# A change to a kernel

A Trainium2 kernel in Tile. Each change is traced through the code before it is run; then its result is given, and at the end why.

## The inputs

From the reference program:

~~~python
kernel_name = 'mk_gnn_resnorm_d1_gnn_r16_466f2a'
~~~

The reference program's inputs, by name, type and shape:

~~~text
x: float32 [3125, 128]
src: int32 [100000]
dst: int32 [100000]
edge_type_5: int32 [100000]
L0_gnn_W_Q: float32 [5, 8, 128, 16]
L0_gnn_W_K: float32 [5, 8, 128, 16]
L0_gnn_W_V: float32 [5, 8, 128, 16]
L0_gnn_attn_bias: float32 [5, 8]
L0_gnn_out_proj_w: float32 [128, 128]
L0_gnn_out_proj_b: float32 [128]
L0_gnn_ln_gamma: float32 [128]
L0_gnn_ln_beta: float32 [128]
~~~

## The kernel

This version passes the check below. Parts that the changes do not touch are left out, as marked.

~~~python
from contextlib import ExitStack
import concourse.bass as bass
import concourse.tile as tile
from concourse import mybir
from concourse._compat import with_exitstack
from concourse.masks import make_identity
F32 = mybir.dt.float32
BF16 = mybir.dt.bfloat16
I32 = mybir.dt.int32
AF = mybir.ActivationFunctionType
ALU = mybir.AluOpType
AX = mybir.AxisListType
PSUM = bass.MemoryType.PSUM
DRAM = bass.MemoryType.DRAM
P = 128
N = 3125
NT = 25
NP = NT * P
R = 5
HEADS = 8
HD = 16
H = 128
E = 100000
C = 782
# ... lines 25 to 27 left out
KVW = 2 * H
SW = H + 2 * HEADS
J = 34
# ... lines 31 to 34 left out
GE = 512
T = GE // P
NGR = -(-E // GE)
HG = 99
HR = NGR - HG
G3 = 3
STEPS = [G3] * ((NGR - 4) // G3) + [2, 2]
NST = len(STEPS)
G0 = [sum(STEPS[:k]) for k in range(NST + 1)]
AT = [(k, i) for k in range(NST) for i in range(STEPS[k])]
WN = 25
WR = WN * R
RH = 3
QN = 8
QR = QN * R
NTILE = -(-E // P)
LANES = R * HEADS
L3 = G3 * LANES
SEG = 64
WIDE = GE + 2 * SEG
MW = WIDE + 1
# ... lines 56 to 64 stand in the diff
    ctx: ExitStack,
    tc: tile.TileContext,
    x: bass.AP,
    src: bass.AP,
    dst: bass.AP,
    edge_type: bass.AP,
    w_q: bass.AP,
    w_k: bass.AP,
    w_v: bass.AP,
    attn_bias: bass.AP,
    out_w: bass.AP,
    out_b: bass.AP,
    gamma: bass.AP,
    beta: bass.AP,
    out: bass.AP,
):
    nc = tc.nc
    flag = ctx.enter_context(tc.tile_pool(name="flag", bufs=1))
# ... lines 83 to 93 left out
assert G0[-1] == NGR
# ... lines 95 to 98 left out
def full_at(b):
    last = P * E // N * (b + 1) + slack(b + 1)
    return -(-min(E, last) // GE) - 1 if b < NT - 1 else NGR - 1
def tiles_of(g):
    return -(-min(GE, E - g * GE) // P)
def block_of(g):
    return min(
        b for b in range(NT)
        if b == NT - 1 or P * E // N * (b + 1) - slack(b + 1) >= min(E, (g + 1) * GE)
    )
def windowed_path(
    tc, n_bad_i, x, src, dst, edge_type, w_q, w_k, w_v, attn_bias, out_w, out_b, gamma, beta, out
):
    nc = tc.nc
    ctx = ExitStack()
    const = ctx.enter_context(tc.tile_pool(name="const", bufs=1))
    dram = ctx.enter_context(tc.tile_pool(name="dram", bufs=1, space=DRAM))
    kv_d = dram.tile([((NT - 1) * P + 64) * R, KVW], F32, name="kv_d")
    q_d = dram.tile([NP * R * 3, H], BF16, name="q_d")
    key_d = dram.tile([NGR, GE], BF16, name="key_d")
    msk_d = dram.tile([NGR, MW], BF16, name="msk_d")
    def keep(name, shape, dt=F32):
        return const.tile(shape, dt, name=name)
# ... lines 122 to 128 stand in the diff
    out_wT = keep("out_wT", [P, H])
    gamma_t = keep("gamma_t", [P, H])
    beta_t = keep("beta_t", [P, H])
# ... lines 132 to 141 stand in the diff
    pps = pre.enter_context(tc.tile_pool(name="pps", bufs=1, space=PSUM))
    work = pre.enter_context(tc.tile_pool(name="work", bufs=2))
    ident = keep("ident", [P, P])
    make_identity(nc, ident)
    full = (NT - 1) * P
    xn = keep("xn", [P, NT, H])
    nc.vector.memset(xn[:, NT - 1, :], 0.0)
    fr = load.tile([1, NGR * T], I32, name="fr")
    nc.vector.memset(fr[:, NTILE:], 0)
    wn = load.tile([2 * R * HEADS, H * HD], F32, name="wn")
    wnq = load.tile([R * HEADS, H * HD], F32, name="wnq")
    def load_x(c0, c1):
        nc.sync.dma_start(
            xn[:, c0:c1, :], x[c0 * P : c1 * P].rearrange("(i p) h -> p i h", p=P)
        )
    for s, a in enumerate((w_k, w_v)):
# ... lines 158 to 161 left out
    with nc.allow_non_contiguous_dma(reason="one element of each group"):
        nc.sync.dma_start(
            fr[:, : NTILE - 1],
            dst[: (NTILE - 1) * P].rearrange("(o g i) -> o g i", o=1, i=P)[:, :, 0],
        )
        nc.sync.dma_start(
            fr[:, NTILE - 1 : NTILE],
            dst[(NTILE - 1) * P : (NTILE - 1) * P + 1].rearrange("(o g) -> o g", o=1),
        )
    load_x(4, 10)
    def load_rows(name, a, pad):
        t = load.tile([HG, 2, GE], I32, name=name)
        nc.vector.memset(t[:, 1, :], pad)
        nc.sync.dma_start(t[:, 0, :], a[: HG * GE].rearrange("(g i) -> g i", i=GE))
        nc.sync.dma_start(
            t[: HR - 1, 1, :], a[HG * GE : (NGR - 1) * GE].rearrange("(g i) -> g i", i=GE)
        )
        rest = E - (NGR - 1) * GE
        nc.gpsimd.dma_start(
            t[HR - 1 : HR, 1, :rest], a[(NGR - 1) * GE :].rearrange("(g i) -> g i", g=1)
        )
        return t
    mid = SEG + 1
    dst_w = load.tile([HG, 2, mid + GE + SEG], I32, name="dst_w")
    nc.vector.memset(dst_w[:, 1, :], FAR)
    nc.vector.memset(dst_w[:, 0, :mid], -1)
    def rows_of(first, n):
        return bass.AP(
            tensor=dst.tensor, offset=dst.offset + first * GE - mid, ap=[[GE, n], [1, mid + GE + SEG]]
        )
    nc.sync.dma_start(dst_w[1:HG, 0, :], rows_of(1, HG - 1))
    nc.sync.dma_start(dst_w[: HR - 1, 1, :], rows_of(HG, HR - 1))
# ... lines 194 to 196 left out
    rest = E - (NGR - 1) * GE
# ... lines 198 to 251 left out
        (nc.scalar.copy if b in (1, 3) else nc.vector.tensor_copy)(xT, tp)
# ... lines 253 to 340 left out
        for n, (c0, c1) in enumerate(((0, 4), (4, 8), (8, 10))):
# ... lines 342 to 355 left out
    near = load.tile([HG, 2, T], F32, name="near")
    typr = load.tile([HG, 2, GE], F32, name="typr")
    def keys_a():
        nc.vector.tensor_copy(base, dst_r[:, :, 0])
        basef = load.tile([HG, 2], F32, name="basef")
        nc.vector.tensor_copy(basef, base)
        for s in range(2):
            nc.vector.tensor_scalar(
                keyr[:, s, :], dst_r[:, s, :], basef[:, s : s + 1], float(R),
                op0=ALU.subtract, op1=ALU.mult,
            )
        nc.vector.tensor_copy(near, keyr[:, :, ::P])
    def to_rows(rows, t):
        nc.scalar.dma_start(rows[:HG, :], t[:, 0])
        for p0, p1 in ((0, HR - 1), (HR - 1, HR)):
            nc.scalar.dma_start(rows[HG + p0 : HG + p1, :], t[p0:p1, 1])
    def keys_b():
        nc.vector.tensor_tensor(keyr, keyr, typ_r, op=ALU.add)
        keyb = load.tile([HG, 2, GE], BF16, name="keyb")
        nc.vector.tensor_tensor(
            keyb.rearrange("g s (t i) -> g (s t) i", i=P),
            keyr.rearrange("g s (t i) -> g (s t) i", i=P),
            near.rearrange("g s t -> g (s t)")[:, :, None].to_broadcast([HG, 2 * T, P]),
            op=ALU.subtract,
        )
        to_rows(key_d, keyb)
    def keys_c():
        nc.vector.scalar_tensor_tensor(
            kvrow.rearrange("g s i -> g (s i)"), src_r.rearrange("g s i -> g (s i)"), float(R),
            typ_r.rearrange("g s i -> g (s i)"), op0=ALU.mult, op1=ALU.add,
        )
        nc.scalar.copy(typr, typ_r)
    msk = load.tile([HG, 2, MW], BF16, name="msk")
    def masks_a():
        nc.vector.memset(msk[:, :, WIDE:], -BIG)
        nc.vector.tensor_tensor(
            msk[:, :, :WIDE], dst_w[:, :, :WIDE], dst_w[:, :, 1 : WIDE + 1], op=ALU.not_equal
# ... lines 393 to 395 left out
        to_rows(msk_d, msk)
    def along(a, s, put):
        ep = pps.tile([P, T, HG], F32, name="ep", tag="wp", bufs=2)
        for t in range(T):
            nc.tensor.transpose(ep[:, t, :], a[:, s, t * P : (t + 1) * P], ident[:HG, :HG])
        n = HR if s else HG
        put(ep[:, :, :n], slice(s * HG, s * HG + n), n)
    def put_idx(ep, g, n):
        nc.vector.tensor_copy(idx[:, :, g], ep)
    def put_key(ep, g, n):
        nc.scalar.mul(nkey[:, :, g], ep, -1.0)
    def turn_types(s):
        ep = pps.tile([P, T, HG], F32, name="ep", tag="wp", bufs=2)
        for t in range(T):
# ... lines 410 to 426 stand in the diff
            srt[:, :, : GE - 1], dst_r[:, :, : GE - 1], dst_r[:, :, 1:], op=ALU.is_gt
        )
    def count_rows():
        nc.vector.tensor_reduce(vio[:HG, 0:1], srt[:, :, : GE - 1], AX.XY, ALU.add)
    def short_rows():
        nc.vector.tensor_tensor(
            srt[:, :, : GE - SEG], dst_r[:, :, : GE - SEG], dst_r[:, :, SEG:], op=ALU.is_equal
        )
    def count_short():
        nc.vector.tensor_reduce(vio[:HG, 1:2], srt[:, :, : GE - SEG], AX.XY, ALU.add)
    lrf = load.tile([1, 2, NGR], F32, name="lrf")
    def wide_ends():
        nc.vector.tensor_copy(lrf[:, 0, :], lr)
        nc.vector.tensor_tensor(lrf[:, 1, :], lrf[:, 0, :], frf, op=ALU.subtract)
        nc.vector.tensor_scalar(
            lrf[:, 1, :], lrf[:, 1, :], float(WN - 1), None, op0=ALU.is_gt, op1=ALU.add,
            accum_out=vio[0:1, 2:3],
        )
    def counted(col, a, b, op):
        n = a.shape[-1]
        nc.vector.tensor_tensor(lrf[:, 1, :n], a, b, op=op)
        nc.vector.tensor_reduce(vio[0:1, col : col + 1], lrf[:, 1, :n], AX.X, ALU.add)
    def sorted_ends():
        counted(3, lrf[:, 0, : NGR - 1], frf[:, 1:], ALU.is_gt)
# ... lines 451 to 454 left out
    def short_tiles():
        spans = load.tile([HG, 2, T], F32, name="spans")
# ... lines 457 to 459 left out
        nc.vector.tensor_scalar(
            spans, spans, float(QN - 1), None, op0=ALU.is_gt, op1=ALU.add,
            accum_out=vio[:HG, 6:7],
        )
        last = load.tile([1, 1], F32, name="last")
        nc.vector.tensor_tensor(
            last, lr[:, NGR - 1 :], fr[:, NTILE - 1 : NTILE], op=ALU.subtract
        )
        nc.vector.tensor_scalar(
            vio[0:1, 7:8], last, float(QN - 1), None, op0=ALU.is_gt
        )
    def checks():
        vp = pps.tile([P, 8], F32, name="vp", tag="tr", bufs=2)
        nc.tensor.matmul(vp, ones, vio, start=True, stop=True)
        nc.vector.tensor_reduce(vio[:, 0:1], vp, AX.X, ALU.add)
        nc.vector.tensor_scalar_add(n_bad_i, vio[0:1, 0:1], -float(PADS + 1))
# ... lines 476 to 509 left out
    for b in range(NT):
        if b + 4 < NT:
            xT[b + 4] = turn(b + 4)
        table(b, xT.pop(b))
        for f in side.get(b, ()):
            f()
    types(1, (3, 4))()
    def store_rows(b, q3):
        nc.sync.dma_start(
            q_d[b * P * R * 3 : (b + 1) * P * R * 3, :].rearrange("(p c) h -> p (c h)", c=3 * R),
            q3.rearrange("p r s h -> p (r s h)"),
        )
    first_q = 4
    live = {}
    def groups(k):
        return range(G0[k], G0[k + 1]) if 0 <= k < NST else ()
    def starts(table, a, b, engine):
        _, at = nc.values_load_multi_w_load_instructions(
            table[0:1, a:b],
            engines=[engine],
            min_val=0,
            max_val=(N - 1) * (R * 3 if table is first15 else 1),
            skip_runtime_bounds_check_because="destinations are nodes",
        )
# ... lines 534 to 553 stand in the diff
        nc.tensor.transpose(tp, xn[:, b, :], ident)
        made["xt", b] = xt = work.tile([P, P], F32, name="xT", bufs=6)
        nc.scalar.copy(xt, tp)
        made["q3", b] = work.tile([P, R, 3, H], BF16, name="q3", bufs=3)
    def product_q(b, c0, c1):
        n_ = c1 - c0
        pr = pps.tile([P, 4, H], F32, name="pr", tag="pr", bufs=4)
        nc.tensor.matmul(pr[:, :n_], made["xt", b], wq[:, c0:c1, :], start=True, stop=True)
        made["pr", b, c0] = pr[:, :n_]
        nc.scalar.copy(made["q3", b][:, c0:c1, 0, :], pr[:, :n_])
    def parts_q(b, c0, c1):
        pr, q3 = made["pr", b, c0], made["q3", b][:, c0:c1]
        nc.vector.tensor_tensor(pr, pr, q3[:, :, 0, :], op=ALU.subtract)
        nc.scalar.copy(q3[:, :, 1, :], pr)
        nc.vector.tensor_tensor(q3[:, :, 2, :], pr, q3[:, :, 1, :], op=ALU.subtract)
    halves = [(b, c0, c1) for b in range(first_q) for c0, c1 in ((0, RH), (RH, R))]
    fetch_keys(0)
    fetch_keys(1)
    turned_q(0)
    turned_q(1)
    for n, (b, c0, c1) in enumerate(halves):
        product_q(b, c0, c1)
        if c0 and b + 2 < first_q:
            turned_q(b + 2)
        for h in halves[max(n - 1, 0) : n] + (halves[-1:] if n == len(halves) - 1 else []):
            parts_q(*h)
            if h[1]:
                store_rows(h[0], made["q3", h[0]])
    count_short()
# ... lines 583 to 598 stand in the diff
        live["tp", b] = tp
    def turned(b):
        live["xT", b] = xT = flow.tile([P, P], F32, name="xTq", bufs=1)
        nc.scalar.copy(xT, live.pop(("tp", b)))
    def queries(b, c0, c1):
        if c0 == 0:
            live["q3", b] = flow.tile([P, R, 3, H], BF16, name="q3", bufs=1)
        pr = ps.tile([P, c1 - c0, H], F32, name="prq", tag="fin")
        nc.tensor.matmul(pr, live["xT", b], wq[:, c0:c1, :], start=True, stop=True)
        live["pr", b, c0] = pr, live["q3", b][:, c0:c1], c1 - c0
    def first_part(b, c0):
        pr, q3, n = live["pr", b, c0]
        nc.scalar.copy(q3[:, :, 0, :], pr)
    def remainder(b, c0):
        pr, q3, n = live.pop(("pr", b, c0))
        nc.vector.tensor_tensor(pr, pr, q3[:, :, 0, :], op=ALU.subtract)
        live["rem", b, c0] = pr, q3
    def second_part(b, c0):
        rem, q3 = live["rem", b, c0]
        nc.scalar.copy(q3[:, :, 1, :], rem)
    def third_part(b, c0):
        rem, q3 = live.pop(("rem", b, c0))
        nc.vector.tensor_tensor(q3[:, :, 2, :], rem, q3[:, :, 1, :], op=ALU.subtract)
    def store_q(b):
        live.pop(("xT", b))
        store_rows(b, live.pop(("q3", b)))
    def fetch_masks(k):
        n = len(groups(k))
        live["mk", k] = mk = flow.tile([L3, MW], BF16, name="mk", bufs=3)
        rows = msk_d[G0[k] : G0[k] + n]
        nc.sync.dma_start(
            mk[: n * LANES, :],
# ... lines 631 to 703 stand in the diff
            ident[p : p + w, p : p + w],
        )
# ... lines 706 to 716 stand in the diff
        nc.scalar.copy(ls[:n], live["lt", k][:n, 2 * SEG : 2 * SEG + GE])
        live["ls", k] = ls
    def scans(k):
        n = len(groups(k)) * LANES
        mk, lt = live.pop(("mk", k)), live["lt", k][:n, SEG : SEG + WIDE]
        nc.vector.tensor_tensor_scan(
            lt, mk[:n, :WIDE], lt, -BIG, op0=ALU.add, op1=ALU.max
        )
        nc.vector.tensor_tensor_scan(
            lt[:, ::-1], mk[:n, WIDE:0:-1], lt[:, ::-1], -BIG, op0=ALU.add, op1=ALU.max
        )
    def less_max(k):
        n = len(groups(k)) * LANES
        lt, ls = live.pop(("lt", k)), live["ls", k]
        nc.vector.scalar_tensor_tensor(
            ls[:n], lt[:n, 2 * SEG : 2 * SEG + GE], floor[:n], ls[:n],
            op0=ALU.max, op1=ALU.subtract,
        )
    def exps(k):
# ... lines 736 to 762 stand in the diff
        at = flow.tile([P, T, WR], F32, name="at", bufs=5)
        n = tiles_of(g)
        for t in range(n):
            nc.scalar.activation(
                at[:, t, :], row_at[:, :WR], AF.Abs, bias=nkey[:, t, g : g + 1], scale=1.0
            )
        nc.scalar.activation(at[:, :n], at[:, :n], AF.Relu, bias=1.0, scale=-1.0)
# ... lines 770 to 776 stand in the diff
        at, wv = live.pop(("at", g)), live["wv", k]
        end = tiles_of(g) - 1
        for t in range(end + 1):
            if g and t == end:
# ... lines 781 to 791 stand in the diff
    def total(k):
        return live["both", k][:, : G3 * PW].rearrange("p (g c) -> p g c", g=G3)
    def norm(k):
        n, pp = len(groups(k)), total(k)
        tot = live["both", k][:, G3 * PW :].rearrange("p (g c) -> p g c", g=G3)[:WR, :n]
        nc.vector.tensor_scalar_add(tot, pp[:WR, :n, H:PW], 1e-12)
        den = flow.tile([WR, G3, HEADS], F32, name="den", bufs=1)[:, :n]
        nc.vector.reciprocal(den, tot)
        o5 = flow.tile([WR, G3, H], F32, name="o5")
        nc.vector.tensor_tensor(
            o5[:, :n].rearrange("p g (k d) -> p g k d", d=HD),
            pp[:WR, :n, :H].rearrange("p g (k d) -> p g k d", d=HD),
            den[:, :, :, None].to_broadcast([WR, n, HEADS, HD]),
            op=ALU.mult,
        )
        live["o5", k] = o5
        live.pop(("both", k))
    def relations(k):
        o5 = live.pop(("o5", k))
        live["nodes", k] = nodes = ps.tile([P, G3, WN], F32, name="nodes", tag="fin")
        for i, g in enumerate(groups(k)):
            nc.tensor.matmul(nodes[:, i], o5[:, i], rsum[:WR], start=True, stop=True)
    def by_node(k):
        for i, f in enumerate(starts(first, G0[k], G0[k + 1], ACTE)):
            nc.scalar.copy(oT[:, bass.ds(f, WN)], live["nodes", k][:, i])
    def project(b, tag="fin"):
        n = min(P, N - b * P)
        pj = ps.tile([P, H], F32, name="pj", tag=tag)
        nc.tensor.matmul(pj[:n], oT[:, b * P : b * P + n], out_wT, start=True, stop=False)
        nc.tensor.matmul(pj[:n], ones[0:1, :n], lift, start=False, stop=True)
        live["pj", b] = pj
    def pair():
        return flow.tile([P, 2, nc.vector.BN_AGGR_DIM], F32, name="mv", bufs=4)
    def moments(mv, h, n):
        stats = flow.tile([P, nc.vector.BN_STATS_DIM], F32, name="stats")
# ... lines 827 to 835 left out
    def residual(b):
        n = min(P, N - b * P)
        xb = xn[:, b, :]
        h = flow.tile([P, H], F32, name="h", bufs=3)
        nc.vector.tensor_tensor(h[:n], live.pop(("pj", b))[:n], xb[:n], op=ALU.add)
        moments(live["mv", b][:, 0, :], h[:n], n)
        live["h", b] = h
    def roots(b, c0=0, c1=2):
        sd = flow.tile([P, 2], F32, name="sd")
        nc.scalar.activation(
            sd[:, c0:c1], live["mv", b][:, c0:c1, 1], AF.Sqrt, bias=eps_t, scale=1.0
        )
        live["sd", b] = sd, c0, c1
    def norms(b):
        sd, c0, c1 = live.pop(("sd", b))
        mv = live["mv", b]
        nc.vector.reciprocal(sd[:, c0:c1], sd[:, c0:c1])
        if b < NT and c0 == 0:
            n = min(P, N - b * P)
            h = live.pop(("h", b))
            nc.vector.scalar_tensor_tensor(
                h[:n], h[:n], mv[:n, 0, 0:1], gamma_t[:n], op0=ALU.subtract, op1=ALU.mult
            )
            y = flow.tile([P, H], F32, name="y")
            nc.vector.scalar_tensor_tensor(
                y[:n], h[:n], sd[:n, 0:1], xn[:n, b, :], op0=ALU.mult, op1=ALU.add
            )
            if ("mv", b + 1) not in live:
                live["mv", b + 1] = pair()
                nc.vector.memset(live["mv", b + 1], 0.0)
            nxt = live["mv", b + 1]
            moments(nxt[:, 1, :], y[:n], n)
            live["y", b] = y
        if b and c1 == 2:
            n = min(P, N - (b - 1) * P)
            z = flow.tile([P, H], F32, name="z")
            nc.vector.tensor_scalar(
                z[:n], live.pop(("y", b - 1))[:n], mv[:n, 1, 0:1], sd[:n, 1:2],
                op0=ALU.subtract, op1=ALU.mult,
            )
            live["z", b - 1] = z
# ... lines 877 to 901 stand in the diff
    fetch_keys(2)
    fetch_rows(2)
    def take(k):
# ... lines 905 to 1065 stand in the diff
    store_z(rest[0])
    roots(NT, 1, 2)
    norms(NT)
    store_z(rest[1])
    ctx.close()
@with_exitstack
def general_path(
    ctx: ExitStack,
    tc: tile.TileContext,
    x: bass.AP,
    src: bass.AP,
    dst: bass.AP,
    edge_type: bass.AP,
    w_q: bass.AP,
    w_k: bass.AP,
    w_v: bass.AP,
    attn_bias: bass.AP,
    out_w: bass.AP,
    out_b: bass.AP,
    gamma: bass.AP,
    beta: bass.AP,
    out: bass.AP,
):
    nc = tc.nc
    const = ctx.enter_context(tc.tile_pool(name="const", bufs=1))
    dram = ctx.enter_context(tc.tile_pool(name="dram", bufs=1, space=DRAM))
    ps = ctx.enter_context(tc.tile_pool(name="ps", bufs=1, space=PSUM))
    q_tab = dram.tile([NROW + 1, QW], F32, name="q_tab")
    kv_tab = dram.tile([NROW + 1, KVW], F32, name="kv_tab")
# ... lines 1095 to 1097 left out
    edges = ctx.enter_context(tc.tile_pool(name="edges", bufs=1))
# ... lines 1099 to 1104 left out
    load = load_ctx.enter_context(tc.tile_pool(name="load", bufs=1))
    def load_edges(name, a, pad):
# ... lines 1107 to 1111 left out
        rest = E - 127 * C
        nc.sync.dma_start(t[127:128, :rest], a[127 * C : E].rearrange("(p c) -> p c", p=1))
# ... lines 1114 to 1138 left out
    before = const.tile([P, P], F32, name="before")
    nc.vector.tensor_scalar(before, step_i, 0.0, None, op0=ALU.is_gt)
# ... lines 1141 to 1155 left out
    def scatter(table, group):
        for j in range(C):
            st = nc.gpsimd.indirect_dma_start(
                out=table[:, :],
                out_offset=bass.IndirectOffsetOnAxis(ap=pos_i[:, j : j + 1], axis=0),
                in_=pay[:, j, :],
                in_offset=None,
# ... lines 1163 to 1171 left out
    def rank_by_digit(n_values):
# ... lines 1173 to 1175 left out
        with tc.For_i(0, n_values, 1):
            nc.vector.tensor_scalar(here, digit, value, None, op0=ALU.is_equal)
            nc.vector.tensor_tensor_scan(run, ones_c, here, 0.0, op0=ALU.mult, op1=ALU.add)
            both = ps.tile([P, 2], F32, name="small", tag="small", bufs=2)
# ... lines 1180 to 1208 left out
    with tc.tile_pool(name="proj", bufs=2) as proj:
# ... lines 1210 to 1246 left out
    with tc.tile_pool(name="hist", bufs=2) as hist:
# ... lines 1248 to 1253 left out
        for g in range(NG):
            hot = hist.tile([P, 2, J, P], BF16, name="hot")
# ... lines 1256 to 1281 left out
        last = hist.tile([P, P], F32, name="last", bufs=1)
        nc.vector.tensor_tensor(last, first[:, :P], ends[:, 0, :], op=ALU.add)
        nc.vector.scalar_tensor_tensor(last, n_edges, 0.0, last, op0=ALU.is_gt, op1=ALU.mult)
        nc.vector.tensor_scalar_add(last_i, last, float(EP))
    idx = edges.tile([P, C, 2], I32, name="idx")
# ... lines 1287 to 1293 left out
    with tc.tile_pool(name="flow", bufs=2) as flow:
        old = None
        for g in range(NG):
            j0 = g * J
            q = flow.tile([P, J, QW], F32, name="q")
            kv = flow.tile([P, J, KVW], F32, name="kv")
            for j in range(J):
                for t, tab, col in ((q, q_tab, 1), (kv, kv_tab, 0)):
                    nc.gpsimd.indirect_dma_start(
                        out=t[:, j, :],
                        out_offset=None,
                        in_=tab[:, :],
                        in_offset=bass.IndirectOffsetOnAxis(
# ... lines 1307 to 1314 left out
            lg = flow.tile([P, J, HEADS], F32, name="lg")
# ... lines 1316 to 1329 left out
            ex = flow.tile([P, 2, J, HEADS], F32, name="ex")
# ... lines 1331 to 1365 left out
            old = st
        nc.vector.tensor_copy(trail, old[:, J - 1, :])
    with tc.tile_pool(name="carry", bufs=1) as carry:
# ... lines 1369 to 1372 left out
        same = carry.tile([P, P], F32, name="same")
# ... lines 1374 to 1381 left out
        shut = carry.tile([P, P], F32, name="shut")
# ... lines 1383 to 1410 left out
        end = carry.tile([P, 1], F32, name="end")
        nc.vector.tensor_reduce(end, lead, AX.X, ALU.add)
        end_i = carry.tile([P, 1], I32, name="end_i")
        nc.vector.tensor_tensor(end_i, end, row0, op=ALU.add)
        got = carry.tile([P, SW], F32, name="got")
        nc.gpsimd.indirect_dma_start(
            out=got,
            out_offset=None,
            in_=states[:, :],
            in_offset=bass.IndirectOffsetOnAxis(ap=end_i, axis=0),
        )
        new = carry.tile([P, SW], F32, name="new")
# ... lines 1423 to 1428 left out
        add = carry.tile([P, H + HEADS], F32, name="add")
# ... lines 1430 to 1440 left out
        nc.gpsimd.indirect_dma_start(
            out=states[:, :],
            out_offset=bass.IndirectOffsetOnAxis(ap=end_i, axis=0),
            in_=new,
            in_offset=None,
        )
    with tc.tile_pool(name="node", bufs=3) as node:
# ... lines 1448 to 1456 left out
        for i in range(NT):
            sg = node.tile([P, R, SW], F32, name="sg")
            for r in range(R):
                a = r * NT + i
                nc.gpsimd.indirect_dma_start(
                    out=sg[:, r, :],
                    out_offset=None,
                    in_=states[:, :],
                    in_offset=bass.IndirectOffsetOnAxis(ap=last_i[:, a : a + 1], axis=0),
# ... lines 1466 to 1509 left out
def kernel(**inputs):
# ... lines 1511 to 1515 left out
    for name in _INS:
        a = np.ascontiguousarray(inputs[name])
        arrays[f"in_{name}"] = a
        args.append(
            nc.dram_tensor(f"in_{name}", a.shape, mybir.dt.from_np(a.dtype), kind="ExternalInput").ap()
        )
    args.append(nc.dram_tensor("out_0", (N, H), F32, kind="ExternalOutput").ap())
# ... lines 1523 to 1526 left out
~~~

## The check

Each version is built for the chip and then run in the instruction-level simulator with its race detector on. The run must end, and the outputs must be finite and agree with the reference within bounds. A version can fail by a data race, a semaphore race, a deadlock, NaN or inf, wrong values, a read of memory that it has not written, or a refusal by the build. The simulator fills memory that was never written with NaN and refuses most reads of bytes that still belong to an earlier tile. Tile gives a tile its slot at its first write; tiles of one tag take their slots in the order in which the code first writes them, while other ready work may be reordered; a deadlock over slots is found when the kernel is built.

## Change 1, to the kernel above

~~~diff
--- before.py
+++ after.py
@@ -56,9 +56,11 @@
 PADS = GE - SEG - (E - (NGR - 1) * GE) + (2 * HG - NGR) * (GE - SEG)
 PW = H + HEADS
 FAR = 4000
-AHEAD = 3
-KVB = 6
+KVB = 5
 KVA = 3
+NT0 = NGR * T
+B0 = [0] + [T * g + 1 for g in G0[1:-1]] + [NT0]
+TB = T * G3 + 1
 SHUT = -(2.0 ** 126)
 @with_exitstack
 def gnn_kernel(
@@ -122,7 +124,7 @@
     idx = keep("idx", [P, T, NGR], I32)
     nkey = keep("nkey", [P, T, NGR])
     over = keep("over", [P, NGR, R])
-    shut = keep("shut", [P, NST, R, T * G3], BF16)
+    shut = keep("shut", [P, R, NT0], BF16)
     first = keep("first", [1, NGR], I32)
     first15 = keep("first15", [1, NGR * T], I32)
     oT = keep("oT", [P, N + WN])
@@ -132,10 +134,10 @@
     floor = keep("floor", [L3, 1])
     lift = keep("lift", [1, H])
     wq = keep("wq", [P, R, H])
-    def kv_tile(i):
-        pool = ctx.enter_context(tc.tile_pool(name=f"kvp{i}", bufs=1))
-        return pool.tile([P, T * G3, KVW], F32, name=f"kv{i}")
-    early = [kv_tile(i) for i in range(KVA)]
+    def kv_tile(name, n):
+        pool = ctx.enter_context(tc.tile_pool(name=f"pool_{name}", bufs=1))
+        return pool.tile([P, n * T * G3, KVW], F32, name=name)
+    early = kv_tile("kv_early", KVA)
     ahead = ctx.enter_context(tc.tile_pool(name="ahead", bufs=1))
     pre = ExitStack()
     load = pre.enter_context(tc.tile_pool(name="load", bufs=1))
@@ -410,17 +412,11 @@
             nc.tensor.transpose(ep[:, t, :], typr[:, s, t * P : (t + 1) * P], ident[:HG, :HG])
         return ep
     def put_typ(ep, s, r):
-        done, g0, n = 0, s * HG, HR if s else HG
-        while done < n:
-            k0 = AT[g0 + done][0]
-            i = STEPS[k0]
-            m = min(sum(c == i for c in STEPS[k0:]), (n - done) // i)
-            nc.vector.tensor_scalar(
-                shut[:, k0 : k0 + m, r, : T * i].rearrange("p k (t i) -> p k t i", i=i),
-                ep[:, :, done : done + m * i].rearrange("p t (k i) -> p k t i", i=i),
-                float(r), SHUT, op0=ALU.not_equal, op1=ALU.mult,
-            )
-            done += m * i
+        n = HR if s else HG
+        nc.vector.tensor_scalar(
+            shut[:, r, s * HG * T : (s * HG + n) * T].rearrange("p (g t) -> p t g", t=T),
+            ep[:, :, :n], float(r), SHUT, op0=ALU.not_equal, op1=ALU.mult,
+        )
     srt = load.tile([HG, 2, GE], BF16, name="srt")
     def sorted_rows():
         nc.vector.tensor_tensor(
@@ -534,20 +530,16 @@
         return at
     SPE, ACTE = mybir.EngineType.SP, mybir.EngineType.Activation
     def fetch_keys(k):
-        gs = groups(k)
-        n = len(gs)
-        live["kt", k] = kt = ahead.tile([3 * QR, G3, GE], BF16, name="kt", bufs=2)
-        nc.sync.dma_start(
-            kt[:, :n].rearrange("w g e -> w (g e)"),
-            key_d[gs[0] : gs[0] + n].rearrange("g e -> (g e)").partition_broadcast(3 * QR),
-        )
+        n = B0[k + 1] - B0[k]
+        live["kt", k] = kt = ahead.tile([3 * QR, TB * P], BF16, name="kt", bufs=2)
+        keys = key_d.rearrange("g e -> (g e)")[B0[k] * P : B0[k + 1] * P]
+        nc.sync.dma_start(kt[:, : n * P], keys.partition_broadcast(3 * QR))
     def fetch_rows(k):
-        gs = groups(k)
-        n = len(gs)
-        live["qw", k] = qw = ahead.tile([3 * QR, T * G3, H], BF16, name="qw", bufs=3)
-        for i, g in enumerate(gs):
-            for t, f in enumerate(starts(first15, g * T, (g + 1) * T, SPE)):
-                nc.sync.dma_start(qw[:, t * n + i, :], q_d[bass.ds(f, 3 * QR), :])
+        live["qw", k] = qw = ahead.tile([3 * QR, TB, H], BF16, name="qw", bufs=3)
+        for a in range(B0[k], B0[k + 1], T):
+            b = min(a + T, B0[k + 1])
+            for j, f in enumerate(starts(first15, a, b, SPE)):
+                nc.sync.dma_start(qw[:, a + j - B0[k], :], q_d[bass.ds(f, 3 * QR), :])
     made = {}
     def turned_q(b):
         tp = pps.tile([P, P], F32, name="tp", tag="tr", bufs=2)
@@ -583,16 +575,32 @@
     checks()
     pre.close()
     ps = ctx.enter_context(tc.tile_pool(name="ps", bufs=1, space=PSUM))
-    kvs_ = early + [kv_tile(i) for i in range(KVA, KVB)]
+    small = ps.tile([P, 3, T * G3, HEADS], F32, name="small")
+    late = kv_tile("kv_late", KVB - KVA)
     flow = ctx.enter_context(tc.tile_pool(name="flow", bufs=2))
+    def place(k):
+        at = k % KVB
+        return (early, at * T * G3) if at < KVA else (late, (at - KVA) * T * G3)
+    def runs(a, b):
+        out_ = []
+        for q in range(a, b):
+            k = AT[q // T][0]
+            kv, at = place(k)
+            at += q - T * G0[k]
+            if out_ and out_[-1][0] is kv and out_[-1][2] == at:
+                out_[-1][2] += 1
+            else:
+                out_.append([kv, at, at + 1])
+        return out_
     def gather(k):
-        kv, n = kvs_[k % KVB], len(groups(k))
-        for i, g in enumerate(groups(k)):
-            for t in range(tiles_of(g)):
-                nc.gpsimd.indirect_dma_start(
-                    out=kv[:, t * n + i, :], out_offset=None, in_=kv_d[:, :],
-                    in_offset=bass.IndirectOffsetOnAxis(ap=idx[:, t, g : g + 1], axis=0),
-                )
+        for q in range(B0[k], min(B0[k + 1], NTILE)):
+            ((kv, at, _),) = runs(q, q + 1)
+            nc.gpsimd.indirect_dma_start(
+                out=kv[:, at, :], out_offset=None, in_=kv_d[:, :],
+                in_offset=bass.IndirectOffsetOnAxis(
+                    ap=idx[:, q % T, q // T : q // T + 1], axis=0
+                ),
+            )
     def turn_q(b):
         tp = ps.tile([P, P], F32, name="tp", tag="fin")
         nc.tensor.transpose(tp, xn[:, b, :], ident)
@@ -631,73 +639,89 @@
             bass.AP(tensor=rows.tensor, offset=rows.offset, ap=[[MW, n], [0, LANES], [1, MW]]),
         )
     def spot(k):
-        n = len(groups(k))
-        hot = ahead.tile([3 * QR, G3, GE], BF16, name="hot", bufs=2)
+        n = (B0[k + 1] - B0[k]) * P
+        hot = ahead.tile([3 * QR, TB * P], BF16, name="hot", bufs=2)
         nc.vector.tensor_scalar(
             hot[:, :n], live.pop(("kt", k))[:, :n], row_in[: 3 * QR], None, op0=ALU.is_equal
         )
         live["hot", k] = hot
     def spread_q(k):
-        hot, qw, n = live.pop(("hot", k)), live.pop(("qw", k)), len(groups(k))
+        hot, qw = live.pop(("hot", k)), live.pop(("qw", k))
+        n = B0[k + 1] - B0[k]
         live["qe", k] = qe = ps.tile([P, T * G3, H], F32, name="qe")
-        for i in range(n):
-            for t in range(T):
-                nc.tensor.matmul(
-                    qe[:, t * n + i, :], hot[:, i, t * P : (t + 1) * P], qw[:, t * n + i, :],
-                    start=True, stop=True,
-                )
+        dest = [qe[:, j, :] for j in range(min(n, T * G3))]
+        if k == 0:
+            live["qe0"] = qe0 = ps.tile([P, H], F32, name="qe0", tag="fin")
+            dest = [qe0] + dest
+        for j in range(n):
+            nc.tensor.matmul(
+                dest[j], hot[:, j * P : (j + 1) * P], qw[:, j, :], start=True, stop=True
+            )
     def heads(a):
         return a.rearrange("p g (k d) -> p g k d", d=HD)
     def products(k):
-        n = T * len(groups(k))
-        kv, qe = kvs_[k % KVB], live.pop(("qe", k))
+        a, b = B0[k], B0[k + 1]
+        qe = live.pop(("qe", k))
+        if k == 0:
+            live["prod0"] = prod = flow.tile([P, 1, H], F32, name="prod0", bufs=1)
+            ((kv, c0, c1),) = runs(0, 1)
+            nc.vector.tensor_tensor(
+                prod[:, 0, :], kv[:, c0, :H], live.pop("qe0"), op=ALU.mult
+            )
+            a = 1
         live["prod", k] = prod = flow.tile([P, T * G3, H], F32, name="prod", bufs=1)
-        nc.vector.tensor_tensor(prod[:, :n], kv[:, :n, :H], qe[:, :n], op=ALU.mult)
+        n = 0
+        for kv, c0, c1 in runs(a, b):
+            m = n + c1 - c0
+            nc.vector.tensor_tensor(prod[:, n:m], kv[:, c0:c1, :H], qe[:, n:m], op=ALU.mult)
+            n = m
     def lanes_of(k):
         if ("lx", k) not in live:
-            live["lx", k] = flow.tile([P, T * (G3 + 1), R, HEADS], F32, name="lx", bufs=3)
+            live["lx", k] = flow.tile([P, T * (G3 + 1), R, HEADS], F32, name="lx", bufs=2)
         return live["lx", k]
-    def near(a, k, p, i):
-        q = slice(p, p + SEG)
+    def closed(a, lg, q0):
+        n, m = lg.shape[1], a.shape[1]
         nc.vector.tensor_tensor(
             a,
-            live["lg", k][q, i : i + 1, :].to_broadcast([SEG, R, HEADS]),
-            shut[q, k, :, i : i + 1].to_broadcast([SEG, R, HEADS]),
+            lg[:, :, None, :].to_broadcast([P, n, R, HEADS]).rearrange(
+                "p (g u) r k -> p g u r k", g=m
+            ),
+            shut[:, :, q0 : q0 + n].rearrange("p r n -> p n r")[:, :, :, None].to_broadcast(
+                [P, n, R, HEADS]
+            ).rearrange("p (g u) r k -> p g u r k", g=m),
             op=ALU.add,
         )
-    def logits(k, lg=None):
+    def logits(k):
         n = len(groups(k))
-        if lg is None:
-            lg = ps.tile([P, T * G3 * HEADS], F32, name="lg", tag="small")
-        lg = live["lg", k] = lg[:, : T * n * HEADS].rearrange("p (t k) -> p t k", k=HEADS)
-        nc.vector.tensor_reduce(lg, heads(live.pop(("prod", k))[:, : T * n]), AX.X, ALU.add)
-        if k:
-            near(lanes_of(k - 1)[:SEG, len(groups(k - 1)) + 1], k, 0, 0)
+        lx = lanes_of(k)
+        into = lx.rearrange("p (u j) r k -> p j u r k", u=T)
+        a, m = max(B0[k], 1), B0[k + 1] - max(B0[k], 1)
+        if k == 0:
+            l0 = small[:, 2:, 0]
+            nc.vector.tensor_reduce(l0, heads(live.pop("prod0")), AX.X, ALU.add)
+            closed(into[:, 0:1, T - 1 :], l0, 0)
+            nc.vector.memset(lx[P - SEG :, (T - 2) * (G3 + 1)], 0.0)
+        lg = small[:, 1, :m]
+        nc.vector.tensor_reduce(lg, heads(live.pop(("prod", k))[:, :m]), AX.X, ALU.add)
+        if m == T * n:
+            closed(into[:, 1 : n + 1], lg, a)
         else:
-            nc.vector.memset(lanes_of(0)[P - SEG :, (T - 1) * (G3 + 1)], 0.0)
-        lx = lanes_of(k)
-        nc.vector.tensor_tensor(
-            lx.rearrange("p (t j) r k -> p t j r k", t=T)[:, :, 1 : n + 1],
-            lg[:, :, None, :].to_broadcast([P, T * n, R, HEADS]).rearrange(
-                "p (t i) r k -> p t i r k", t=T
-            ),
-            shut[:, k, :, : T * n].rearrange("p r n -> p n r")[:, :, :, None].to_broadcast(
-                [P, T * n, R, HEADS]
-            ).rearrange("p (t i) r k -> p t i r k", t=T),
-            op=ALU.add,
-        )
-        del live["lg", k]
+            closed(into[:, 1:n], lg[:, : T * (n - 1)], a)
+            closed(into[:, n : n + 1, : T - 1], lg[:, T * (n - 1) :], a + T * (n - 1))
+            nc.vector.memset(lx[:SEG, (T - 1) * (G3 + 1) + n], 0.0)
     def pass_on(k):
         n = len(groups(k))
         if k + 1 < NST:
-            nc.scalar.copy(
-                lanes_of(k + 1)[P - SEG :, (T - 1) * (G3 + 1)],
-                live["lx", k][P - SEG :, (T - 1) * (G3 + 1) + n],
-            )
-        else:
-            nc.vector.memset(live["lx", k][:SEG, n + 1], 0.0)
-    def turned_lanes(k, c, p, w, j):
+            lanes_of(k + 1)
+            new, old = (
+                live["lx", j].rearrange("p (u j) r k -> p u j (r k)", u=T)[:, T - 2 :]
+                for j in (k + 1, k)
+            )
+            nc.scalar.copy(new[:, :, 0], old[:, :, n])
+        del live["lx", k]
+    def turned_lanes(k, c, p, w, t, j):
         n = len(groups(k))
+        j += (t + T - 1) % T * (G3 + 1)
         nc.tensor.transpose(
             live["lt", k][: n * LANES, c : c + w],
             live["lx", k][p : p + w, j : j + n].rearrange("p g r k -> p (g r k)"),
@@ -706,11 +730,9 @@
     def turn_logits(k, room=None):
         live["lt", k] = ps.tile([L3, 4 * GE // 2], F32, name="lt") if room is None else room
         for t in range(T):
-            turned_lanes(k, 2 * SEG + t * P, 0, P, t * (G3 + 1) + 1)
-        turned_lanes(k, SEG, P - SEG, SEG, (T - 1) * (G3 + 1))
-    def turn_next(k):
-        turned_lanes(k, 2 * SEG + GE, 0, SEG, 2)
-        del live["lx", k]
+            turned_lanes(k, 2 * SEG + t * P, 0, P, t, 1 if t else 0)
+        turned_lanes(k, SEG, P - SEG, SEG, T - 1, 0)
+        turned_lanes(k, 2 * SEG + GE, 0, SEG, 0, 1)
     def keep_logits(k):
         n = len(groups(k)) * LANES
         ls = flow.tile([L3, GE], F32, name="ls", bufs=3)
@@ -736,27 +758,27 @@
         n = len(groups(k)) * LANES
         ls = live["ls", k]
         nc.scalar.activation(ls[:n], ls[:n], AF.Exp, scale=-0.25)
-    def turn_exps(k, tag="small"):
+    def turn_exps(k):
         n = len(groups(k))
         ls = live.pop(("ls", k))
-        ex = ps.tile([P, T * G3, HEADS], F32, name="ex", tag=tag)[:, : T * n]
+        ex = small[:, 0, : T * n]
         for t in range(T):
             nc.tensor.matmul(
-                ex[:, t * n : (t + 1) * n], ls[: n * LANES, t * P : (t + 1) * P],
+                ex.rearrange("p (i t) k -> p t i k", t=T)[:, t],
+                ls[: n * LANES, t * P : (t + 1) * P],
                 gather_heads[: n * LANES, :n], start=True, stop=True,
             )
         live["ex", k] = ex
-    def weights(k, wv=None):
+    def weights(k):
         n = T * len(groups(k))
-        if wv is None:
-            wv = flow.tile([P, T * G3, PW], F32, name="wv")
+        live["wv", k] = wv = flow.tile([P, T * G3, PW], F32, name="wv")
         nc.scalar.copy(wv[:, :n, H:], live["ex", k])
-        live["wv", k] = wv
     def weigh(k):
         n = T * len(groups(k))
-        wv, kv, ex = live["wv", k], kvs_[k % KVB], live.pop(("ex", k))
+        wv, ex = live["wv", k], live.pop(("ex", k))
+        kv, at = place(k)
         nc.vector.tensor_tensor(
-            heads(wv[:, :n, :H]), heads(kv[:, :n, H:]),
+            heads(wv[:, :n, :H]), heads(kv[:, at : at + n, H:]),
             ex[:, :, :, None].to_broadcast([P, n, HEADS, HD]), op=ALU.mult,
         )
     def places(g):
@@ -770,7 +792,6 @@
         live["at", g] = at
     def sums(g):
         k, i = AT[g]
-        n = len(groups(k))
         if i == 0 and ("both", k) not in live:
             live["both", k] = ps.tile([P, G3 * (PW + HEADS)], F32, name="both")
         pp = total(k)[:, i]
@@ -781,11 +802,11 @@
                 last, j = AT[g - 1]
                 nc.tensor.matmul(
                     pp[:R], over[:, g, :],
-                    live["wv", last][:, (T - 1) * len(groups(last)) + j, :],
+                    live["wv", last][:, T * j + T - 1, :],
                     start=False, stop=False,
                 )
             nc.tensor.matmul(
-                pp[:WR], at[:, t, :], wv[:, t * n + i, :], start=(t == 0), stop=(t == end)
+                pp[:WR], at[:, t, :], wv[:, T * i + t, :], start=(t == 0), stop=(t == end)
             )
         if i == 0:
             live.pop(("wv", k - 1), None)
@@ -877,25 +898,25 @@
     def store_z(b):
         n = min(P, N - b * P)
         nc.sync.dma_start(out[b * P : b * P + n, :], live.pop(("z", b))[:n, :])
-    done_at = {b: min(AT[full_at(b)][0] + 3, NST + 1) for b in range(NT)}
+    done_at = {b: AT[full_at(b)][0] + 2 for b in range(NT)}
     for b in range(1, NT):
         done_at[b] = max(done_at[b], done_at[b - 1] + 1)
-    done_at[NT] = done_at[NT - 1] + 1
-    block_at = {k: b for b, k in done_at.items()}
+    block_at = {k: b for b, k in done_at.items() if k < NST}
+    rest = [b for b in range(NT) if done_at[b] >= NST]
     q_from = {}
     for b in range(first_q, NT):
-        need = AT[min(g for g in range(NGR) if min(block_of(g) + 1, NT - 1) >= b)][0]
-        q_from[b] = need - 6
+        q = T * min(g for g in range(NGR) if min(block_of(g) + 1, NT - 1) >= b)
+        q_from[b] = max(k for k in range(NST) if B0[k] <= q) - 6
     for b in range(NT - 2, first_q - 1, -1):
         q_from[b] = min(q_from[b], q_from[b + 1] - 2)
     assert q_from[first_q] >= 0
     q_at = {k: b for b, k in q_from.items()}
-    gathered = -1
-    for gathered in range(KVA):
-        gather(gathered)
+    for k in range(KVA):
+        gather(k)
     fetch_rows(0)
     fetch_rows(1)
     fetch_masks(0)
+    fetch_masks(1)
     spot(0)
     spread_q(0)
     spot(1)
@@ -905,161 +926,105 @@
         if k + 3 < NST:
             fetch_keys(k + 3)
             fetch_rows(k + 3)
-        if k + 1 < NST:
-            fetch_masks(k + 1)
-        if block_at.get(k - 2):
-            store_z(block_at[k - 2] - 1)
-    def finish(k):
-        if groups(k):
-            norm(k)
-            relations(k)
-            by_node(k)
-    def shares(k):
-        scans(k)
-        less_max(k)
-        exps(k)
-    def exped(k):
-        turn_exps(k)
-        weights(k)
-    def lanes_turned(k):
-        turn_logits(k)
-        keep_logits(k)
-    for k in range(NST - 1):
-        new, old = k >= 1, bool(groups(k - 2))
+        if k + 2 < NST:
+            fetch_masks(k + 2)
+    for k in range(NST):
+        new, old = k >= 1, k >= 2
         q0 = q_at.get(k)
         q, c0, c1 = (
             (q_at[k - 1], 0, RH) if k - 1 in q_at
             else (q_at[k - 2], RH, R) if k - 2 in q_at else (None, 0, 0)
         )
         done, rooted = block_at.get(k), block_at.get(k - 1)
-        sum_g, place_g = list(groups(k - 2)), list(groups(k - 2))[1:]
+        place_g, sum_g = list(groups(k - 1)), list(groups(k - 1))
         def place_next():
             if place_g:
                 places(place_g.pop(0))
         def sum_next():
             if sum_g:
                 sums(sum_g.pop(0))
-        while gathered + 1 < NST and gathered + 1 <= k + AHEAD:
-            gathered += 1
-            gather(gathered)
         if q is not None:
             queries(q, c0, c1)
             first_part(q, c0)
-        if old:
-            exped(k - 2)
+        place_next()
         if new:
-            lanes_turned(k - 1)
+            weights(k - 1)
         products(k)
-        spread_q(k + 1)
+        if k + 1 < NST:
+            spread_q(k + 1)
         if q is not None:
             remainder(q, c0)
             second_part(q, c0)
-        place_next()
-        if groups(k - 3):
-            norm(k - 3)
+        if old:
+            norm(k - 2)
         if q is not None:
             third_part(q, c0)
-        if groups(k - 3):
-            relations(k - 3)
-            by_node(k - 3)
         if old:
-            weigh(k - 2)
+            relations(k - 2)
+            by_node(k - 2)
+        place_next()
+        logits(k)
+        turn_logits(k)
+        keep_logits(k)
+        if new:
+            weigh(k - 1)
+        if k + KVA < NST:
+            gather(k + KVA)
+        pass_on(k)
+        place_next()
         sum_next()
-        logits(k)
-        pass_on(k)
-        if q0 is not None:
-            turn_q(q0)
-            turned(q0)
-        place_next()
-        if new:
-            turn_next(k - 1)
+        scans(k)
+        if done is not None:
+            project(done)
+        sum_next()
+        sum_next()
+        less_max(k)
+        exps(k)
+        turn_exps(k)
         if k + 2 < NST:
             spot(k + 2)
-        sum_next()
-        if done is not None:
-            project(done)
-        if new:
-            shares(k - 1)
-        take(k)
-        if c0:
-            store_q(q)
-        if groups(k - 1):
-            places(G0[k - 1])
-        sum_next()
         if rooted is not None:
             norms(rooted)
         if done is not None:
             shifted(done)
             residual(done)
-            if k < NST - 2:
-                roots(done)
+            roots(done)
+        if q0 is not None:
+            turn_q(q0)
+            turned(q0)
+        take(k)
+        if c0:
+            store_q(q)
+        if rooted:
+            store_z(rooted - 1)
     k = NST - 1
-    o = k - 2
-    rest = [b for b in range(NT) if done_at[b] >= k]
     begun = rest[0] - 1
-    assert done_at[begun] == k - 1 and rest == [NT - 2, NT - 1]
+    assert rest == [NT - 2, NT - 1] and done_at[begun] < k
     assert full_at(rest[0]) < G0[k] and len(groups(k)) == 2
-    exped(o)
-    lanes_turned(k - 1)
-    places(G0[o] + 1)
-    products(k)
-    norm(o - 1)
-    relations(o - 1)
-    by_node(o - 1)
-    weigh(o)
-    sums(G0[o])
     room = ps.tile([P, T * G3, H], F32, name="qe").rearrange("p n h -> p (n h)")
-    logits(k, room[:, 2 * GE :])
-    turn_next(k - 1)
-    places(G0[o] + 2)
-    pass_on(k)
-    turn_logits(k, room[:L3, : 2 * GE])
-    turn_next(k)
-    sums(G0[o] + 1)
-    scans(k - 1)
-    places(G0[k - 1])
-    keep_logits(k)
-    less_max(k - 1)
-    exps(k - 1)
-    scans(k)
-    exped(k - 1)
-    less_max(k)
-    exps(k)
-    weigh(k - 1)
-    sums(G0[o] + 2)
-    turn_exps(k, "lt")
-    weights(k, kvs_[(k - 3) % KVB][:, :, :PW])
+    live["both", k] = room[:, : G3 * (PW + HEADS)]
+    places(G0[k])
+    weights(k)
+    places(G0[k] + 1)
+    norm(k - 1)
+    relations(k - 1)
+    by_node(k - 1)
     weigh(k)
-    live["both", k - 1] = room[:, 2 * GE : 2 * GE + G3 * (PW + HEADS)]
-    places(G0[k - 1] + 1)
-    sums(G0[k - 1])
-    roots(begun)
-    places(G0[k])
-    norm(o)
-    relations(o)
-    by_node(o)
-    norms(begun)
+    project(rest[0])
     for b in rest:
         shifted(b)
     roots(rest[0], 1, 2)
-    store_z(begun - 1)
     norms(rest[0])
     store_z(begun)
-    sums(G0[k - 1] + 1)
-    places(G0[k] + 1)
-    norm(k - 1)
     sums(G0[k])
-    relations(k - 1)
-    by_node(k - 1)
-    sums(G0[k] + 1)
-    project(rest[0], "small")
-    norm(k)
     residual(rest[0])
     roots(rest[0], 0, 1)
+    sums(G0[k] + 1)
+    norms(rest[0])
+    norm(k)
     relations(k)
     by_node(k)
     project(rest[1])
-    norms(rest[0])
     residual(rest[1])
     roots(rest[1])
     norms(rest[1])
~~~

### Trace

1. The diff in order.
 - Constants: AHEAD is dropped, KVB goes from 6 to 5, and NT0, B0 and TB are new.
 - `shut` becomes [P, R, NT0].
 - kv tiles become one early tile (3 steps) and one late tile (2 steps).
 - `put_typ` writes in tile order.
 - `fetch_keys` and `fetch_rows` go by tile ranges B0.
 - `small` becomes one lasting PSUM tile; `place` and `runs` are new, and `gather` is rewritten.
 - `spot`, `spread_q`, `products`, `logits`, `pass_on` and the turns follow the shifted ranges, with `qe0` in tag fin.
 - `lx` drops to 2 buffers; `ex`, `wv` and `sums` index group-major.
 - `done_at`, `q_from`, the main loop and the tail are rewritten.

2. Numbers. NGR=196, T=4, NT0=784, NTILE=782, NST=66 (64 steps of 3, then 2 and 2). B0[0]=0, B0[1]=13, B0[2]=25, B0[64]=769, B0[65]=777, B0[66]=784. Step 0 holds 13 tiles, steps 1 to 63 hold 12, step 64 holds 8 and step 65 holds 7. TB=13 covers the largest.

3. `shut`: half 0 writes tiles 0..395 and half 1 writes 396..783, as "p (g t) -> p t g" against `ep[:, :, :n]` of [P, 4, n]. Every column has a writer if `types` covers all r; that list is left out, but its calls are unchanged. Index g*4+t is the tile number used by `closed`.

4. Keys: the flat slice for k=65 ends at 784*128 = 196*512, the whole of key_d. `kt` and `hot` are [120, 1664] and only `:n` is read. `qw` for k=0 loads 4+4+4+1 rows, index `a + j - B0[k]` = 0..12. Slots: `fetch_rows(k+3)` follows `spread_q(k)` of the previous trip (3 buffers), and kt(k+3) reuses the slot that `spot(k+1)` finished with. No cycle.

5. Is q_d stored before it is fetched? For block b, K is the step whose B0 range holds the first needy tile, and q_from = K-6. `turn_q` is at K-6, the two halves at K-5 and K-4, and `store_q` at the end of K-4. `fetch_rows(K)` is in `take(K-3)`, so the store comes first. A group that opens a step now maps one step earlier, as it must. The assert q_from[4] >= 0 depends on `slack`, which is left out: with small slack g is near 22, q=88, K=7, giving 1. It would take a slack above about 2500 edges to fail.

6. kv ring. `gather(0)` writes early 0..12, `gather(2)` writes early 25..35 and late 0. In trip k, `gather(k+3)` writes slot (k-2)%5 positions 1..11 and slot (k-1)%5 position 0. Is slot k-1 still being read? `weigh(k-1)` stands just above the gather, and slot k-2 was weighed the trip before; Tile's access tracking orders the DMA after them. Last: tiles 782 and 783 are not gathered. They sit at early 6 and 7, written by step 60, so they are finite, and `sums` stops at `tiles_of(195)`=2.

7. `products`: k=0 takes `prod0` from early 0 and `qe0`, then runs(1,13) is early 1..12, one run of 12. k=2: early 25..35 then late 0, two runs, n going 11 then 12. k=4: late 13..23, then early 0. Each operand pair is SBUF times PSUM, with one PSUM tensor input. `dest` has 13 entries at k=0.

8. Lanes. `into[:, j, u]` is lx index u*4+j. Tile a=4*G0[k]+1 goes to j=1, u=0, so t=1..3 sit at u=t-1 with j=i+1, and t=0 at u=3 with j=i. `turned_lanes` adds (t+3)%4*4: t=0 begins at 12+0, t=1 at 0+1. The left halo is t=3, u=2, j=0; the right halo is t=0 at j=1. All agree.
 Who writes j=0? `pass_on` copies u=2,3 from old j=n to new j=0 on all partitions. At k=0, `closed(into[:, 0:1, T - 1 :], l0, 0)` writes index 12 and the memset writes index 8 on partitions 64..127, the half read.
 k=64: m=8=T*n. k=65: m=7; the two `closed` calls fill j=1 and j=2, u=0..2, with shut from 777 and 781; the memset at index 14 on 0..63 covers the last right halo. No unwritten byte is read.

9. `lx` with 2 buffers: lx(k+1) is first written in `pass_on(k)`, and lx(k-1) was last read in `pass_on(k-1)`. This closes.

10. PSUM. small 1 bank (1152 B), qe 3, lt 2, fin 1, both 1: eight. Does one `small` bank shared by PE, DVE and ACT collide? The Trainium skill says same-bank access by two engines errors whatever the address, but the slices belong to one tensor, and Tile serializes same-bank pairs within a tensor. `start=True` clears bits, not data, and nothing accumulates there, so `lg` and `l0` survive. ex(k) is written after `weigh(k-1)`.

11. fin, one slot: qe0 ends in `products(0)`; within a trip prq ends at `third_part`, nodes at `by_node`, pj at `residual`, and tp at `turned`. Each tile is fully read before the next is first written in program order. lt is turned, scanned and popped in one trip; the transposes fill columns 64..703, without crossing column 512 inside one write, and `scans` reads exactly those.

12. `turn_exps` writes "(i t)" order, `weigh` reads kv at T*i+t, and `sums` uses T*i+t and, for the carry, T*j+3. These are consistent. wv(k) with 2 buffers needs wv(k-2), last read by the first `sums` of step k-1 in trip k; `weights(k)` comes in trip k+1. mk, 3 buffers: mk(k+2) follows `scans(k)`.

13. Projection: `by_node(k-2)` precedes `project` in trip k, and done_at is full step + 2. full_at(23) is about 192, step 64, done at 66; block 22 is near step 61, done at 63, normed at 64. So rest=[23,24] for any small positive slack. In the tail `by_node(64)` comes before `project(23)` and `by_node(65)` before `project(24)`. z 22 comes from `norms(23)` with columns 1..2, before y 23 is made. both(65) is 1728 B at the start of qe, inside one bank, after `products(65)` released it. The body of `shifted` is left out.

14. Space. The pre phase gains 512 each for kt and hot and 768 for qw, less 80 for shut, about 1.7 KiB; its total cannot be formed from the printed lines. The later phase falls by 12 KiB of kv and 2.5 KiB of lx.

15. Weighing. No fault was found. The riskiest new access is the halo of the shifted lanes, closed by `nc.scalar.copy(new[:, :, 0], old[:, :, n])` with the two edge memsets. What remains is the unseen `slack` and the pre-phase space. A pass is forecast.

Verdict before the run: it passes the check (chance of passing: 83 in 100).

### Result

The version passed the check.

## Why change 1 passed

A near version deadlocked:

~~~text
DeadlockException: Deadlock detected!
Tile lg_1271 (needed by I-1272, InstTensorReduce from kernel.py::706) is waiting for a slot of tag 'small' of pool 'ps' (bufs=1); all of that tag's slots are held by ex_1191.
Tile kt_1542 (needed by I-1543, InstDMACopy from kernel.py::536) is waiting for a slot of tag 'kt' (without tag= or offset=, a tile's tag is its name) of pool 'ahead' (bufs=2); all of that tag's slots are held by kt_1198, kt_1358.
If the tiles on a line above must be live at the same time, raise bufs= for their tag or give some of them another tag.
  line 1489, in kernel: with tile.TileContext(nc) as tc:
~~~

From that version to this one:

~~~diff
--- before.py
+++ after.py
@@ -576,4 +576,5 @@
     pre.close()
     ps = ctx.enter_context(tc.tile_pool(name="ps", bufs=1, space=PSUM))
+    small = ps.tile([P, 3, T * G3, HEADS], F32, name="small")
     late = kv_tile("kv_late", KVB - KVA)
     flow = ctx.enter_context(tc.tile_pool(name="flow", bufs=2))
@@ -691,17 +692,15 @@
             op=ALU.add,
         )
-    def logits(k, lg=None):
+    def logits(k):
         n = len(groups(k))
         lx = lanes_of(k)
         into = lx.rearrange("p (u j) r k -> p j u r k", u=T)
         a, m = max(B0[k], 1), B0[k + 1] - max(B0[k], 1)
-        if lg is None:
-            lg = ps.tile([P, 2 * T * G3 * HEADS], F32, name="lg", tag="small")
         if k == 0:
-            l0 = lg[:, T * G3 * HEADS :][:, :HEADS].rearrange("p (t k) -> p t k", k=HEADS)
+            l0 = small[:, 2:, 0]
             nc.vector.tensor_reduce(l0, heads(live.pop("prod0")), AX.X, ALU.add)
             closed(into[:, 0:1, T - 1 :], l0, 0)
             nc.vector.memset(lx[P - SEG :, (T - 2) * (G3 + 1)], 0.0)
-        lg = lg[:, : m * HEADS].rearrange("p (t k) -> p t k", k=HEADS)
+        lg = small[:, 1, :m]
         nc.vector.tensor_reduce(lg, heads(live.pop(("prod", k))[:, :m]), AX.X, ALU.add)
         if m == T * n:
@@ -760,8 +759,8 @@
         ls = live["ls", k]
         nc.scalar.activation(ls[:n], ls[:n], AF.Exp, scale=-0.25)
-    def turn_exps(k, tag="small"):
+    def turn_exps(k):
         n = len(groups(k))
         ls = live.pop(("ls", k))
-        ex = ps.tile([P, T * G3, HEADS], F32, name="ex", tag=tag)[:, : T * n]
+        ex = small[:, 0, : T * n]
         for t in range(T):
             nc.tensor.matmul(
~~~

The weak place is the order around `small`. Each trip runs `logits(k)`, which writes `lg`, before `weigh(k-1)`, whose `live.pop(("ex", k))` is the last use of the previous step's shares.

In the near version `lg` and `ex` were separate tiles of tag 'small' with one slot. The message says `lg_1271`, needed by I-1272 (InstTensorReduce), waited for the slot held by `ex_1191`. Likely the missing release was that of `weigh(k-1)`, a vector instruction written after that reduce; the message does not name it. The second line, `kt_1542` waiting on `kt_1198` and `kt_1358`, is likely a consequence: `spot`, which frees `kt`, is also vector work behind the stuck reduce.

The passing version writes `small = ps.tile([P, 3, T * G3, HEADS], F32, name="small")` once. `ex` is `small[:, 0, : T * n]`, `lg` is `small[:, 1, :m]` and `l0` is `small[:, 2:, 0]`. No slot changes hands, so the reduce need not wait for `weigh(k-1)`, and the slices do not overlap. The tile takes 1152 B, one bank; Tile orders the engines that share a bank within a tensor. The deciding rule, that a tile waits until its tag's slot is free, comes from the message.

On a chip. No chip run of this version is shown, and a pass in the simulator leaves that open.

The trace in hindsight. The forecast was right. Step 10 is nearest to the cause: it shows that the three parts of `small` fit one bank, that `lg` and `l0` survive and that "ex(k) is written after `weigh(k-1)`". It does not say that `logits(k)` precedes `weigh(k-1)`, the order that likely made separate tiles of one slot deadlock, so the reason is only partly given. Recounts hold: 8 banks, 1152 B, columns 64 to 703, B0[64]=769 and B0[65]=777. Steps 3, 5 and 13 rested on left-out `types` calls, `slack` and `shifted`, and step 14 on a space total it could not form; the pass settles these for the build and the checked inputs.

To carry over. When a software pipeline is reordered and its engines keep the written order (`tc.manual_schedule`), check for each one-slot tag that the last reader of the held tile is written before the next tile's first write; if not, separate slices of one lasting tile remove the slot wait, at the price of same-bank ordering in PSUM.
